# A change to a kernel

A Trainium2 kernel in Tile for eight cores. Each change is traced through the code before it is run; then its result is given, and at the end why.

## The reference

~~~python
import numpy as np
import jax
import jax.numpy as jnp
def _softmax(x, axis=-1):
    return jax.nn.softmax(x, axis=axis)
def _gelu(x):
    return jax.nn.gelu(x, approximate=True)
def _silu(x):
    return jax.nn.silu(x)
def _sigmoid(x):
    return jax.nn.sigmoid(x)
def _layernorm(x, axis=-1, eps=1e-05):
    m = jnp.mean(x, axis=axis, keepdims=True)
    v = jnp.var(x, axis=axis, keepdims=True)
    return (x - m) / jnp.sqrt(v + eps)
def _scatter_add(tgt, idx, src, axis=0):
    return tgt.at[idx].add(src)
def _segment_sum(src, seg, n):
    return jax.ops.segment_sum(src, seg, n)
kernel_name = 'mk_rec_standalone_d1_rec_r8_7e6605'
def setup_float32(seed: int=0):
    np.random.seed(seed)
    _w = jnp.asarray
    def _rec_inputs():
        import jax
        import jax.numpy as jnp
        _rk = jax.random.key(0)
        r_emb_inputs = 7.22013e-05 + 1.00017 * jax.random.normal(jax.random.fold_in(_rk, 1), (2048, 16, 256), jnp.float32)
        return r_emb_inputs
    r_emb_inputs = _rec_inputs()
    def _L0_rec_setup():
        import jax, jax.numpy as jnp
        import numpy as np
        NUM_FIELDS = 16
        EMBED = 256
        BATCH = 256
        NUM_PAIRS = NUM_FIELDS * (NUM_FIELDS - 1) // 2
        key = jax.random.key(0)
        k1, k2, k3 = jax.random.split(key, 3)
        emb_inputs = jax.random.normal(k1, (BATCH, NUM_FIELDS, EMBED), dtype=jnp.float32)
        bound = 1.0 / np.sqrt(NUM_PAIRS)
        weight = jax.random.uniform(k2, (NUM_PAIRS, EMBED, EMBED), dtype=jnp.float32, minval=-bound, maxval=bound)
        bias = jax.random.uniform(k3, (NUM_PAIRS, EMBED), dtype=jnp.float32, minval=-bound, maxval=bound)
        return {'emb_inputs': emb_inputs, 'weight': weight, 'bias': bias}
    _L0_rec_all = _L0_rec_setup()
    _L0_rec_in = {k: v for k, v in _L0_rec_all.items() if k in ('weight', 'bias')}
    del _L0_rec_all
    return {'r_emb_inputs': r_emb_inputs, 'L0_rec_weight': _L0_rec_in['weight'], 'L0_rec_bias': _L0_rec_in['bias']}
def reference_float32(r_emb_inputs, L0_rec_weight, L0_rec_bias):
    import jax
    import jax.numpy as jnp
    def _L0_rec_ref(emb_inputs, weight, bias):
        import jax, jax.numpy as jnp
        import numpy as np
        NUM_FIELDS = 16
        EMBED = 256
        BATCH = 256
        NUM_PAIRS = NUM_FIELDS * (NUM_FIELDS - 1) // 2
        row_idx, col_idx = np.triu_indices(NUM_FIELDS, k=1)
        p = emb_inputs[:, row_idx]
        q = emb_inputs[:, col_idx]
        out = jnp.einsum('bpe,pef->bpf', p, weight) * q + bias
        return out
    y = _L0_rec_ref(r_emb_inputs, L0_rec_weight, L0_rec_bias)
    return y
_drawn_inputs = setup_float32
def setup_float32(seed=0):
    import zlib
    import numpy as np
    out = dict(_drawn_inputs(seed))
    spreads = {}
    factors = {}
    for name, (base, spread) in spreads.items():
        noise = np.random.default_rng([zlib.crc32(name.encode()), seed]).standard_normal(out[name].shape)
        drawn = base * np.exp(spread * noise) if base else spread * noise
        out[name] = jnp.asarray(drawn.astype(out[name].dtype))
    for name, factor in factors.items():
        out[name] = (out[name] * factor).astype(out[name].dtype)
    return out
def setup_inputs():
    return {k: jnp.asarray(v).astype(jnp.bfloat16) for k, v in setup_float32(0).items()}
def reference(**inputs):
    out = reference_float32(**{k: v.astype(jnp.float32) for k, v in inputs.items()})
    return jax.tree.map(lambda v: v.astype(jnp.bfloat16), out)
~~~

## The kernel

This version passes the check below.

~~~python
import numpy as np
import concourse.bass as bass
from concourse import mybir
from concourse.libnrt import (
    PhysicalAddress,
    get_dma_mask_from_physical,
    logical_to_physical_core_id,
)
from concourse.masks import make_identity
F, E, P = 16, 256, 128
PAIRS = [(i, j) for i in range(F) for j in range(i + 1, F)]
NP = len(PAIRS)
CH = 8
NCH = NP // CH
BT = 2
BF = mybir.dt.bfloat16
F32 = mybir.dt.float32
MUL, ADD = mybir.AluOpType.mult, mybir.AluOpType.add
NARM = 256
def input_shard_spec():
    return {"r_emb_inputs": (("core_a", "core_b", "hbm"), None, None)}
def segments(p0, n):
    out = []
    for p in range(p0, p0 + n, 2):
        (i0, j0), (i1, j1) = PAIRS[p], PAIRS[p + 1]
        out.append((p, [(0, 2, i0, j0)] if i0 == i1 else [(0, 1, i0, j0), (1, 1, i1, j1)]))
    return out
def kernel(tc, ins, outs):
    nc = tc.nc
    x, w, bias = ins["r_emb_inputs"], ins["L0_rec_weight"], ins["L0_rec_bias"]
    out = outs[0]
    POOL, SP = mybir.EngineType.Pool, mybir.EngineType.SP
    with (
        tc.sbuf_pool(name="const", bufs=1) as const,
        tc.sbuf_pool(name="wts", bufs=1) as wpool,
        tc.sbuf_pool(name="res", bufs=3) as rpool,
        tc.sbuf_pool(name="tmp", bufs=4) as tpool,
        tc.psum_pool(name="ps", bufs=4) as ps,
        tc.psum_pool(name="psb", bufs=2) as psb,
        tc.psum_pool(name="pst", bufs=2) as pst,
    ):
        ident = const.tile([P, P], BF, name="ident")
        make_identity(nc, ident[:])
        bias_sb = const.tile([NP, E], BF, name="bias_sb")
        xs = const.tile([P, BT, F, E], BF, name="xs")
        xT = const.tile([P, F - 1, 2, BT * P], BF, name="xT")
        slots = [const.tile([P, BT, CH, E], BF, name=f"slot{p}") for p in range(1, 8)]
        for b in range(BT):
            nc.sync.dma_start(out=xs[:, b], in_=x[b * P : (b + 1) * P])
        nc.scalar.dma_start(out=bias_sb[:], in_=bias[:, :])
        wt = [wpool.tile([P, CH, 2, E], BF, name=f"wt{k}") for k in range(4)]
        def load_w(c):
            nc.scalar.dma_start(
                out=wt[c % 4][:],
                in_=w[c * CH : (c + 1) * CH].rearrange("n (p k) f -> p n k f", k=2),
            )
        done_T = set()
        def transpose_field(i):
            if i in done_T:
                return
            done_T.add(i)
            pt = pst.tile([P, 2, BT * P], BF, name="pt")
            for b in range(BT):
                xv = xs[:, b, i].rearrange("p (e k) -> p k e", k=2)
                for k in range(2):
                    nc.tensor.transpose(pt[:, k, b * P : (b + 1) * P], xv[:, k], ident[:])
            nc.scalar.copy(xT[:, i], pt[:])
        with tc.collective(
            replica_groups=[list(range(8))],
            shared_outs=[s[:] for s in slots],
            sems=8,
        ) as cc:
            rsem, credit = cc.sems[:7], cc.sems[7]
            for c in range(NCH):
                load_w(c)
                res = rpool.tile([P, BT, CH, E], BF, name="res")
                for p, segs in segments(c * CH, CH):
                    for _, _, i, _ in segs:
                        transpose_field(i)
                    r = p - c * CH
                    bp = psb.tile([P, 2, E], F32, name="bp")
                    for h in range(2):
                        nc.tensor.matmul(
                            bp[:, h],
                            lhsT=ident[:NP, p + h : p + h + 1].broadcast_to([NP, P]),
                            rhs=bias_sb[:],
                            start=True,
                            stop=True,
                        )
                    bb = tpool.tile([P, 2, E], BF, name="bb")
                    nc.scalar.copy(bb[:], bp[:])
                    for b in range(BT):
                        acc = ps.tile([P, 2, E], F32, name="acc")
                        for o, n, i, j in segs:
                            for k in range(2):
                                nc.tensor.matmul(
                                    acc[:, o : o + n],
                                    lhsT=xT[:, i, k, b * P : (b + 1) * P],
                                    rhs=wt[c % 4][:, r + o : r + o + n, k],
                                    start=k == 0,
                                    stop=k == 1,
                                )
                        t = tpool.tile([P, 2, E], BF, name="t")
                        for o, n, i, j in segs:
                            nc.vector.tensor_tensor(
                                t[:, o : o + n], acc[:, o : o + n], xs[:, b, j : j + n], MUL
                            )
                        nc.vector.tensor_tensor(res[:, b, r : r + 2], t[:], bb[:], ADD)
                for arm in tc.SwitchCoreId([POOL, SP], n=NARM):
                    lg = arm.logical
                    rank, first = lg % 8, lg - lg % 8
                    def target(r):
                        me = arm.pa.phys
                        dst = logical_to_physical_core_id(first + r, arm.node_id_4, trn_type="TRN2")
                        pa = PhysicalAddress.from_phys(dst)
                        return pa, get_dma_mask_from_physical(me, dst)
                    if rank == 0:
                        for r in range(8):
                            src = res if r == 0 else slots[r - 1]
                            if r:
                                cc.wait_inc(rsem[r - 1], 16 if r < 4 else 8, acquire=[src[:]])
                            for b in range(BT):
                                row = r * BT * P + b * P
                                nc.sync.dma_start(
                                    out=out[row : row + P, c * CH : (c + 1) * CH, :],
                                    in_=src[:, b],
                                )
                        if c + 1 < NCH:
                            for r in range(1, 8):
                                pa, mask = target(r)
                                cc.remote_sem_update(
                                    credit,
                                    pid=pa.pnc,
                                    routing_id=pa.rid,
                                    dma_engine_mask=mask & -mask,
                                    release=[slots[r - 1][:]],
                                )
                    else:
                        pa, mask = target(0)
                        if c:
                            cc.wait_inc(
                                credit, 1, acquire_for_writing=[slots[rank - 1][:]], block_collective=True
                            )
                        cc.remote_dma(
                            slots[rank - 1][:].rearrange("p b n e -> p (b n e)"),
                            res[:].rearrange("p b n e -> p (b n e)"),
                            remote_sem=rsem[rank - 1],
                            pid=pa.pnc,
                            routing_id=pa.rid,
                            dma_engine_mask=mask,
                        )
~~~

## The check

Each version is built for the chip and then run in the instruction-level simulator with its race detector on. The run must end, and the outputs must be finite and agree with the reference within bounds. A version can fail by a data race, a semaphore race, a deadlock, NaN or inf, wrong values, a read of memory that it has not written, or a refusal by the build. The simulator fills memory that was never written with NaN and refuses most reads of bytes that still belong to an earlier tile. Tile gives a tile its slot at its first write; tiles of one tag take their slots in the order in which the code first writes them, while other ready work may be reordered; a deadlock over slots is found when the kernel is built.

## Change 1, to the kernel above

~~~diff
--- before.py
+++ after.py
@@ -1,4 +1,3 @@
-import numpy as np
 import concourse.bass as bass
 from concourse import mybir
 from concourse.libnrt import (
@@ -10,13 +9,17 @@
 F, E, P = 16, 256, 128
 PAIRS = [(i, j) for i in range(F) for j in range(i + 1, F)]
 NP = len(PAIRS)
+BT = 2
 CH = 8
-NCH = NP // CH
-BT = 2
+ROUNDS = [(0, 2), (2, 6)] + [(p, CH) for p in range(8, NP, CH)]
+NR = len(ROUNDS)
+NW = 4
 BF = mybir.dt.bfloat16
 F32 = mybir.dt.float32
 MUL, ADD = mybir.AluOpType.mult, mybir.AluOpType.add
 NARM = 256
+FEEDER = {0: 2, 1: 3}
+FED = {2: 0, 3: 1}
 def input_shard_spec():
     return {"r_emb_inputs": (("core_a", "core_b", "hbm"), None, None)}
 def segments(p0, n):
@@ -25,6 +28,10 @@
         (i0, j0), (i1, j1) = PAIRS[p], PAIRS[p + 1]
         out.append((p, [(0, 2, i0, j0)] if i0 == i1 else [(0, 1, i0, j0), (1, 1, i1, j1)]))
     return out
+def part(tile, n):
+    return tile[:, : BT * n * E]
+def blocks(ap):
+    return ap.rearrange("p (b n e) -> p b n e", b=BT, e=E)
 def kernel(tc, ins, outs):
     nc = tc.nc
     x, w, bias = ins["r_emb_inputs"], ins["L0_rec_weight"], ins["L0_rec_bias"]
@@ -32,28 +39,35 @@
     POOL, SP = mybir.EngineType.Pool, mybir.EngineType.SP
     with (
         tc.sbuf_pool(name="const", bufs=1) as const,
-        tc.sbuf_pool(name="wts", bufs=1) as wpool,
         tc.sbuf_pool(name="res", bufs=3) as rpool,
         tc.sbuf_pool(name="tmp", bufs=4) as tpool,
         tc.psum_pool(name="ps", bufs=4) as ps,
         tc.psum_pool(name="psb", bufs=2) as psb,
         tc.psum_pool(name="pst", bufs=2) as pst,
     ):
-        ident = const.tile([P, P], BF, name="ident")
-        make_identity(nc, ident[:])
         bias_sb = const.tile([NP, E], BF, name="bias_sb")
         xs = const.tile([P, BT, F, E], BF, name="xs")
         xT = const.tile([P, F - 1, 2, BT * P], BF, name="xT")
-        slots = [const.tile([P, BT, CH, E], BF, name=f"slot{p}") for p in range(1, 8)]
-        for b in range(BT):
-            nc.sync.dma_start(out=xs[:, b], in_=x[b * P : (b + 1) * P])
+        heads = [const.tile([P, BT * ROUNDS[0][1] * E], BF, name=f"head{p}") for p in range(1, 8)]
+        slots = [const.tile([P, BT * CH * E], BF, name=f"slot{p}") for p in range(1, 8)]
+        wt = [const.tile([P, CH * 2 * E], BF, name=f"wt{k}") for k in range(NW)]
+        wv = [t[:].rearrange("p (n k f) -> p n k f", k=2, f=E) for t in wt]
+        ident = const.tile([P, P], BF, name="ident")
+        xv = x.rearrange("(b p) f e -> p b f e", p=P)
+        def load_x(eng, f0, f1):
+            eng.dma_start(out=xs[:, :, f0:f1], in_=xv[:, :, f0:f1])
+        def load_w(eng, slot, p0, n, at=0):
+            eng.dma_start(
+                out=wv[slot][:, at : at + n],
+                in_=w[p0 : p0 + n].rearrange("n (p k) f -> p n k f", k=2),
+            )
+        load_x(nc.sync, 0, 3)
+        load_w(nc.scalar, 0, 0, 2)
         nc.scalar.dma_start(out=bias_sb[:], in_=bias[:, :])
-        wt = [wpool.tile([P, CH, 2, E], BF, name=f"wt{k}") for k in range(4)]
-        def load_w(c):
-            nc.scalar.dma_start(
-                out=wt[c % 4][:],
-                in_=w[c * CH : (c + 1) * CH].rearrange("n (p k) f -> p n k f", k=2),
-            )
+        load_x(nc.sync, 3, 9)
+        load_w(nc.scalar, 0, 2, 6, at=2)
+        load_x(nc.sync, 9, F)
+        make_identity(nc, ident[:])
         done_T = set()
         def transpose_field(i):
             if i in done_T:
@@ -61,91 +75,109 @@
             done_T.add(i)
             pt = pst.tile([P, 2, BT * P], BF, name="pt")
             for b in range(BT):
-                xv = xs[:, b, i].rearrange("p (e k) -> p k e", k=2)
+                v = xs[:, b, i].rearrange("p (e k) -> p k e", k=2)
                 for k in range(2):
-                    nc.tensor.transpose(pt[:, k, b * P : (b + 1) * P], xv[:, k], ident[:])
+                    nc.tensor.transpose(pt[:, k, b * P : (b + 1) * P], v[:, k], ident[:])
             nc.scalar.copy(xT[:, i], pt[:])
+        def compute(p0, n, res):
+            ws, w0 = (0, p0) if p0 < CH else ((p0 // CH) % NW, 0)
+            for p, segs in segments(p0, n):
+                for _, _, i, _ in segs:
+                    transpose_field(i)
+                r = p - p0
+                bp = psb.tile([P, 2, E], F32, name="bp")
+                for h in range(2):
+                    nc.tensor.matmul(
+                        bp[:, h],
+                        lhsT=ident[:NP, p + h : p + h + 1].broadcast_to([NP, P]),
+                        rhs=bias_sb[:],
+                        start=True,
+                        stop=True,
+                    )
+                bb = tpool.tile([P, 2, E], BF, name="bb")
+                nc.scalar.copy(bb[:], bp[:])
+                for b in range(BT):
+                    acc = ps.tile([P, 2, E], F32, name="acc")
+                    for o, m, i, j in segs:
+                        for k in range(2):
+                            nc.tensor.matmul(
+                                acc[:, o : o + m],
+                                lhsT=xT[:, i, k, b * P : (b + 1) * P],
+                                rhs=wv[ws][:, w0 + r + o : w0 + r + o + m, k],
+                                start=k == 0,
+                                stop=k == 1,
+                            )
+                    t = tpool.tile([P, 2, E], BF, name="t")
+                    for o, m, i, j in segs:
+                        nc.vector.tensor_tensor(
+                            t[:, o : o + m], acc[:, o : o + m], xs[:, b, j : j + m], MUL
+                        )
+                    nc.vector.tensor_tensor(res[:, b, r : r + 2], t[:], bb[:], ADD)
         with tc.collective(
             replica_groups=[list(range(8))],
-            shared_outs=[s[:] for s in slots],
-            sems=8,
+            shared_outs=[s[:] for s in heads + slots + wt],
+            sems=7 + 7 + NW + 1 + NW,
         ) as cc:
-            rsem, credit = cc.sems[:7], cc.sems[7]
-            for c in range(NCH):
-                load_w(c)
-                res = rpool.tile([P, BT, CH, E], BF, name="res")
-                for p, segs in segments(c * CH, CH):
-                    for _, _, i, _ in segs:
-                        transpose_field(i)
-                    r = p - c * CH
-                    bp = psb.tile([P, 2, E], F32, name="bp")
-                    for h in range(2):
-                        nc.tensor.matmul(
-                            bp[:, h],
-                            lhsT=ident[:NP, p + h : p + h + 1].broadcast_to([NP, P]),
-                            rhs=bias_sb[:],
-                            start=True,
-                            stop=True,
-                        )
-                    bb = tpool.tile([P, 2, E], BF, name="bb")
-                    nc.scalar.copy(bb[:], bp[:])
-                    for b in range(BT):
-                        acc = ps.tile([P, 2, E], F32, name="acc")
-                        for o, n, i, j in segs:
-                            for k in range(2):
-                                nc.tensor.matmul(
-                                    acc[:, o : o + n],
-                                    lhsT=xT[:, i, k, b * P : (b + 1) * P],
-                                    rhs=wt[c % 4][:, r + o : r + o + n, k],
-                                    start=k == 0,
-                                    stop=k == 1,
-                                )
-                        t = tpool.tile([P, 2, E], BF, name="t")
-                        for o, n, i, j in segs:
-                            nc.vector.tensor_tensor(
-                                t[:, o : o + n], acc[:, o : o + n], xs[:, b, j : j + n], MUL
-                            )
-                        nc.vector.tensor_tensor(res[:, b, r : r + 2], t[:], bb[:], ADD)
+            hsem, rsem, wsem = cc.sems[:7], cc.sems[7:14], cc.sems[14 : 14 + NW]
+            credit, wcredit = cc.sems[14 + NW], cc.sems[15 + NW :]
+            for c, (p0, n) in enumerate(ROUNDS):
+                res = rpool.tile([P, BT * CH * E], BF, name="res")
+                compute(p0, n, blocks(part(res, n)))
+                land, lsem = (heads, hsem) if c == 0 else (slots, rsem)
                 for arm in tc.SwitchCoreId([POOL, SP], n=NARM):
                     lg = arm.logical
                     rank, first = lg % 8, lg - lg % 8
                     def target(r):
-                        me = arm.pa.phys
                         dst = logical_to_physical_core_id(first + r, arm.node_id_4, trn_type="TRN2")
                         pa = PhysicalAddress.from_phys(dst)
-                        return pa, get_dma_mask_from_physical(me, dst)
+                        return pa, get_dma_mask_from_physical(arm.pa.phys, dst)
+                    def send(r, dst, src, sem):
+                        pa, mask = target(r)
+                        cc.remote_dma(
+                            dst, src, remote_sem=sem, pid=pa.pnc, routing_id=pa.rid, dma_engine_mask=mask
+                        )
+                    def signal(r, sem, release):
+                        pa, mask = target(r)
+                        cc.remote_sem_update(
+                            sem, pid=pa.pnc, routing_id=pa.rid, dma_engine_mask=mask & -mask, release=release
+                        )
+                    if rank not in FEEDER:
+                        for k in [1, 2, 3] if c == 0 else [c + 3]:
+                            if k * CH < NP:
+                                load_w(nc.sync, k % NW, k * CH, CH)
                     if rank == 0:
                         for r in range(8):
-                            src = res if r == 0 else slots[r - 1]
+                            src = part(res if r == 0 else land[r - 1], n)
                             if r:
-                                cc.wait_inc(rsem[r - 1], 16 if r < 4 else 8, acquire=[src[:]])
-                            for b in range(BT):
-                                row = r * BT * P + b * P
-                                nc.sync.dma_start(
-                                    out=out[row : row + P, c * CH : (c + 1) * CH, :],
-                                    in_=src[:, b],
-                                )
-                        if c + 1 < NCH:
-                            for r in range(1, 8):
-                                pa, mask = target(r)
-                                cc.remote_sem_update(
-                                    credit,
-                                    pid=pa.pnc,
-                                    routing_id=pa.rid,
-                                    dma_engine_mask=mask & -mask,
-                                    release=[slots[r - 1][:]],
-                                )
-                    else:
-                        pa, mask = target(0)
-                        if c:
-                            cc.wait_inc(
-                                credit, 1, acquire_for_writing=[slots[rank - 1][:]], block_collective=True
+                                cc.wait_inc(lsem[r - 1], 16 if r < 4 else 8, acquire=[src])
+                            row = r * BT * P
+                            nc.sync.dma_start(
+                                out=out[row : row + BT * P, p0 : p0 + n, :].rearrange(
+                                    "(b p) n e -> p b n e", p=P
+                                ),
+                                in_=blocks(src),
                             )
-                        cc.remote_dma(
-                            slots[rank - 1][:].rearrange("p b n e -> p (b n e)"),
-                            res[:].rearrange("p b n e -> p (b n e)"),
-                            remote_sem=rsem[rank - 1],
-                            pid=pa.pnc,
-                            routing_id=pa.rid,
-                            dma_engine_mask=mask,
+                    elif c >= 2:
+                        cc.wait_inc(
+                            credit, 1, acquire_for_writing=[slots[rank - 1][:]], block_collective=True
                         )
+                    if rank:
+                        send(0, part(land[rank - 1], n), part(res, n), lsem[rank - 1])
+                    for k in [1, 2] if c == 0 else [c + 2]:
+                        if k * CH >= NP:
+                            continue
+                        if rank in FED:
+                            if rank == 3 and k >= NW:
+                                cc.wait_inc(wcredit[k % NW], 1, acquire_for_writing=[wt[k % NW][:]], block_collective=True)
+                            send(FED[rank], wt[k % NW][:], wt[k % NW][:], wsem[k % NW])
+                        if rank in FEEDER:
+                            cc.wait_inc(wsem[k % NW], 16, acquire=[wt[k % NW][:]])
+                    done_k = c - 1
+                    if rank == 0 and c >= 1 and c + 1 < NR:
+                        for r in range(1, 8):
+                            rel = [slots[r - 1][:]]
+                            if r == 2:
+                                rel.append(wt[done_k % NW][:])
+                            signal(r, credit, rel)
+                    if rank == 1 and c >= 1 and (done_k + NW) * CH < NP:
+                        signal(3, wcredit[done_k % NW], [wt[done_k % NW][:]])
~~~

### Trace

1. Hunks in order.
- Constants: `ROUNDS` becomes (0,2), (2,6), (8,8) … (112,8), so NR = 16. `NW = 4`; `FEEDER` and `FED` pair rank 2 with rank 0 and rank 3 with rank 1.
- `part` and `blocks`: flat views of `res`, `slots` and the new `heads`.
- Tiles: seven `head` tiles; `wt` moves into `const`, flat, with views `wv`; `ident` is made later.
- Loads: x in three field ranges; chunk 0 of w in two pieces.
- `compute`: the old arithmetic, reading `wv[ws]`.
- Collective: `wt` and `heads` join `shared_outs`; 23 semaphores.
- Arms: weight loads for ranks 2..7, weight sends 2→0 and 3→1, `wcredit`, and a credit that starts at round 2.

2. Space per partition: bias 512, xs 16384, xT 15360, heads 14336, slots 57344, wt 32768, ident 256, res 24576, tmp 8192. The sum is 169728 bytes against about 212992 usable. PSUM tags keep 4 + 2 + 2 one-bank buffers, which is eight. Space is no obstacle.

3. Shapes. `part(res, 2)` is [128, 1024], and `blocks` gives [128, 2, 2, 256]; n = 6 gives 3072 columns, n = 8 gives 4096. A head holds exactly 1024. `wv` is [128, 8, 2, 256]; the rhs slice `w0 + r + o : w0 + r + o + m, k` peaks in round 1 at p = 6: w0 = 2, r = 4, rows 6..8. Round 2 has p0 = 8, ws = 1, w0 = 0; round 15 has p0 = 112, ws = 14 % 4 = 2. The output rearrange covers 256 rows as p, b, n, e and matches its source. All shapes agree.

4. Are x and w present before the first reads? Round 0 reads pairs (0,1) and (0,2): fields 0..2, from `load_x(nc.sync, 0, 3)`. Round 1 reaches j = 8, from the load of 3..9. Chunk 0 is written for every rank by the two scalar loads. `ident` is made before `transpose_field` is traced. Tile orders these tracked accesses.

5. PSUM. `bp` has two `start=True` matmuls in one bank. By the Trainium skill's PSUM page, start clears the bank's bits and not its data; neither half accumulates later, so both survive. In a split `acc`, each segment finishes both k before the next starts, so the clear harms no open group.

6. Local weights on ranks 2..7. Round 0 loads k = 1, 2, 3; round 1 loads k = 4 into slot 0, after the second part of chunk 0 has been traced; round 11 loads k = 14; round 12 gives 15*8 = 120 and stops. Round c overwrites slot (c+3)%4 = (c-1)%4, the chunk that round c just computed, so WAR tracking holds it. On rank 2 that chunk was also sent in round c-3, with the tile named as `src`, as `res` is.

7. Fed weights. Rounds 0, 1, 2, 12 send k = (1,2), 3, 4, 14. Ranks 0 and 1 wait `wsem[k % NW]` for 16 in the same round. Chunk k is consumed in round k+1, three rounds after the wait, which names `acquire=[wt[k % NW][:]]`. Every chunk 1..14 arrives before its first read.

8. May rank 2 overwrite a slot rank 0 still reads? At round 2, k = 4 goes to slot 0. Rank 0's round 1 has done_k = 0 and releases `wt[0]` with the credit to r = 2. In general k = c+2 replaces chunk c-2, released at rank 0's round c-1 and waited for at round c. Indices match. The wait lists only `slots[rank - 1][:]`, not `wt`: could the weight send slip ahead? `block_collective=True` on that wait stands before both sends, which are collective operations, so the flag closes it as its name and use show; its implementation is unseen.

9. Rank 3 has its own wait. `k >= NW` gives k = 4..14, eleven waits. Rank 1 signals for done_k = 0..10, eleven signals, each on `wcredit[done_k % NW]`, the same index as k % 4, releasing that slot. Round c needs rank 1's round c-1. Counts balance.

10. Result landing. Round 0 uses heads and `hsem`, round 1 the first use of slots and `rsem`; neither needs credit. Credit is signalled in rounds 1..14 (14 times) and awaited in rounds 2..15 (14 times). Round 2's write to the slots follows the release after rank 0 read round 1. Round 1 fills only 3072 columns and reads only those, by `src = part(...)`.

11. Semaphore reuse. Slices are 0..6, 7..13, 14..17, 18, 19..22: disjoint, 23 in all. The Trainium skill's DMA page warns that two DMAs in flight on one semaphore can satisfy a wait early. k = 1 and 2 use different `wsem`; k = 5 on `wsem[1]` is sent in round 3 only after rank 0's release of chunk 1, whose reads follow the wait for k = 1. For rank 3 the same chain runs through `wcredit`. A second `wcredit[0]` increment (done_k = 4, round 5) follows reads of chunk 4, which followed rank 3's wait. `rsem` and `credit` alternate strictly. No wait can be met by a foreign increment.

12. Is 16 right for 3→1? The passing waits use 16 for senders 1..3 and 8 for 4..7, so ranks 0..3 form the near group; both feeds stay inside it. The mask function itself is unseen.

13. Deadlock. Rank 0 round c waits for results of round c, then rank 2's k = c+2, then signals. Rank 2's sends need only rank 0's round c-1. Rank 3 sends its result before waiting on `wcredit`, which needs rank 1's round c-1; rank 1 there waits on rank 3's round c-1 send. Every edge points to an earlier round, an earlier line, or a same-round result send that itself waits for other ranks only on earlier rounds, so no cycle forms. In the last rounds 13..15 both send and wait skip by `k * CH >= NP`.

14. Each new slot reuse has a matching release and wait. The riskiest access is rank 2's write into rank 0's `wt`, covered by `rel.append(wt[done_k % NW][:])` and the blocking credit wait; next is PE reading after the switch what an arm acquired. No printed line yields a fault, so the forecast is a pass, with some doubt over the unseen handling of `wt` as both shared output and local tile.

Verdict before the run: it passes the check (chance of passing: 70 in 100).

### Result

The version passed the check.

## Why change 1 passed

A near version failed with a semaphore race:

~~~text
concourse.bass_interp.WorkerRaceCondition: Worker process crashed during simulation: 4 (exit code 1)
Worker 4 raised bass_rust.SemaphoreRace: Pool (I-3169) waits for semaphore $120 collective_19_88 >= 1, which can be met by core 1 (I-1794) (incremented it to 1) and also by core 1 (I-3161) (incremented it to 2): on hardware the wait may pass after either.
~~~

From that version to this one:

~~~diff
--- before.py
+++ after.py
@@ -117,8 +117,8 @@
             replica_groups=[list(range(8))],
             shared_outs=[s[:] for s in heads + slots + wt],
-            sems=7 + 7 + NW + 2,
+            sems=7 + 7 + NW + 1 + NW,
         ) as cc:
             hsem, rsem, wsem = cc.sems[:7], cc.sems[7:14], cc.sems[14 : 14 + NW]
-            credit, wcredit = cc.sems[14 + NW :]
+            credit, wcredit = cc.sems[14 + NW], cc.sems[15 + NW :]
             for c, (p0, n) in enumerate(ROUNDS):
                 res = rpool.tile([P, BT * CH * E], BF, name="res")
@@ -169,5 +169,5 @@
                         if rank in FED:
                             if rank == 3 and k >= NW:
-                                cc.wait_inc(wcredit, 1, acquire_for_writing=[wt[k % NW][:]], block_collective=True)
+                                cc.wait_inc(wcredit[k % NW], 1, acquire_for_writing=[wt[k % NW][:]], block_collective=True)
                             send(FED[rank], wt[k % NW][:], wt[k % NW][:], wsem[k % NW])
                         if rank in FEEDER:
@@ -181,3 +181,3 @@
                             signal(r, credit, rel)
                     if rank == 1 and c >= 1 and (done_k + NW) * CH < NP:
-                        signal(3, wcredit, [wt[done_k % NW][:]])
+                        signal(3, wcredit[done_k % NW], [wt[done_k % NW][:]])
~~~

The easiest place to break was rank 3's refill credit from rank 1. Rank 3 waits in Pool (`block_collective=True`) once per chunk k = 4..14, and rank 1 signals for done_k = 0..10.

Rank 1's own `cc.wait_inc(wsem[k % NW], 16, acquire=[wt[k % NW][:]])` executes nothing. It delays rank 1's later reads and writes of that slot.

In the near version, one `wcredit` served all slots. Rank 1's round-1 signal needs the reads of chunk 0 done. Its round-2 signal needs those of chunk 1. Neither depends on rank 3's first wait, and the second increment is not ordered after the first either, so either one can be the increment that meets that wait. The message says this: one Pool wait for >= 1, met by core 1's increment to 1 or to 2. The pair is likely done_k = 0 and 1; only `wcredit` is signalled by rank 1.

Here `signal(3, wcredit[done_k % NW], [wt[done_k % NW][:]])` gives each slot its own count. The next increment of `wcredit[0]`, at done_k = 4, follows the reads of chunk 4. Those follow rank 3's send of chunk 4, which follows its wait.

The rule comes from the message and the settled `wait_inc` behaviour: an increment that a wait did not count must be ordered after that wait or after the increments that it counted.

On a chip. No chip run of this version is shown, and a pass in the simulator leaves that open.

The trace in hindsight. Step 11 decided it: "A second `wcredit[0]` increment (done_k = 4, round 5) follows reads of chunk 4".

False steps:
- 6: "also sent in round c-3" fails at c = 1 (chunk 0 is never sent) and c = 2 (chunk 1 goes in round 0).
- 7: "three rounds after the wait" is two for k = 1 (round 0 to round 2).
- 13: "rank 1 there waits on rank 3's round c-1 send" and rank 0 waiting for "rank 2's k = c+2, then signals". Those waits hold no engine; rank 0's round-c release of `wt` needs chunk c-1. No cycle forms either way.

Steps 8 and 12 leaned on the unseen flag and mask; the settled blocking rule supports 8, and the simulator pass clears 16 for 3→1 there only.

To carry over. When a remote credit guards several buffers, check that each later increment of a semaphore is ordered after the wait that consumed the earlier one, or after the earlier increment itself; a non-blocking `wait_inc` for another slot supplies no such order.
